# A change to a kernel

A Trainium2 kernel in raw Bass. Each change is traced through the code before it is run; then its result is given, and at the end why.

## The inputs

The reference program's inputs, by name, type and shape:

~~~text
L0_attn_a_hidden_states: float32 [2, 1024, 128]
L0_attn_a_Wq: float32 [128, 256]
L0_attn_a_Wk: float32 [128, 256]
L0_attn_a_Wv: float32 [128, 1024]
L0_attn_a_Wo: float32 [1024, 128]
L0_attn_b_rkv_w: float32 [768, 128]
L0_attn_b_out_w: float32 [128, 256]
L0_attn_b_time_decay: float32 [128]
L0_attn_b_time_first: float32 [128]
L0_attn_b_time_decay_rev: float32 [128]
L0_attn_b_time_first_rev: float32 [128]
L0_ffn_wqkv: float32 [2, 128, 1536]
L0_ffn_q_scale: float32 [2, 64]
L0_ffn_k_scale: float32 [2, 64]
L0_ffn_wo: float32 [2, 512, 128]
L0_ffn_ln_g: float32 [2, 128]
L0_ffn_ln_b: float32 [2, 128]
L0_ffn_w1: float32 [2, 128, 682]
L0_ffn_b1: float32 [2, 682]
L0_ffn_w2: float32 [2, 341, 128]
L0_ffn_b2: float32 [2, 128]
~~~

## The kernel

This version passes the check below. Parts that the changes do not touch are left out, as marked.

~~~python
import math
from contextlib import ExitStack
import numpy as np
import concourse.bass as bass
from concourse import mybir
B, N, D = 2, 1024, 128
P = 128
NT = N // P
TOK = B * N
CH = 512
NCH = TOK // CH
LN_EPS = 1e-5
AH, AF, AV = 16, 16, 64
HG = 4
# ... lines 15 to 17 left out
DEPTH, HEADS, DH, WIN = 2, 8, 64, 64
INNER = HEADS * DH
HID = int(D * 4 * 2 / 3)
HC = [(c * P, min(P, HID - c * P)) for c in range(-(-HID // P))]
NG = DEPTH * NT
# ... lines 23 to 25 left out
F32 = mybir.dt.float32
# ... lines 27 to 35 left out
def shape_constants():
    ident = np.eye(P, dtype=np.float32)
    mean = np.full((P, P), 1.0 / D, np.float32)
    m, n = np.arange(P)[:, None], np.arange(P)[None, :]
    causal = (m <= n).astype(np.float32)
    weight = np.full((P, P), 2.0, np.float32)
    weight[9::9, 0] = 1.0
    for h in range(HG):
        weight[32 * h:32 * h + 27:9, 1] = 1.0
    square = np.stack([ident, ident - mean, mean, weight, causal], axis=1)
    q, k = np.arange(WIN)[:, None], np.arange(WIN)[None, :]
    own = np.where(k <= q, 0.0, NEG)
    prev = np.where(k >= q, 0.0, NEG)
    none = np.full((WIN, WIN), NEG)
    mask = np.zeros((P, NT, P), np.float32)
    for t in range(NT):
        mask[:WIN, t] = np.concatenate([own, prev if t else none], axis=1)
        mask[WIN:, t] = np.concatenate([prev, own], axis=1)
    half = np.arange(0, DH, 2, dtype=np.float32)
    inv_freq = (1.0 / np.float32(10000.0) ** (half / np.float32(DH))).astype(np.float32)
    t = np.arange(N, dtype=np.float32)
    freqs = (t[:, None] * inv_freq[None, :]).astype(np.float32)
    freqs = np.concatenate([freqs, freqs], axis=-1).astype(np.float64)
    base = ((half + 0.4 * DH) / (1.4 * DH)).astype(np.float32)
    power = ((t - N // 2) / float(WIN // 2)).astype(np.float32)
    scale = base[None, :].astype(np.float64) ** power[:, None].astype(np.float64)
    scale = np.concatenate([scale, scale], axis=-1)
    sign = np.where(np.arange(DH) < DH // 2, -1.0, 1.0)
    cos, sin = np.cos(freqs), np.sin(freqs) * sign
    rot = np.stack([cos * scale * QK_SCALE, cos / scale, sin * scale * QK_SCALE, sin / scale])
    rot = rot.reshape(4, NT, P, DH).transpose(2, 0, 1, 3).astype(np.float32)
    return (np.ascontiguousarray(square), np.ascontiguousarray(mask.astype(mybir.dt.np(BF16))),
            ident.astype(mybir.dt.np(BF16)), np.ascontiguousarray(rot))
def build(nc, t_in, out):
    nc.disable_value_cache = True
    ctx = ExitStack()
    with ctx:
        def sem(name):
            return ctx.enter_context(nc.semaphore(name))
        def at_least(eng, s, value):
            if isinstance(value, int) and value <= 0:
                return
            eng.wait_ge(s, value)
        bank = ctx.enter_context(nc.psum_tensor("bank", [P, 8, CH], F32))
        ps = [bank[:, i, :] for i in range(8)]
        def sb(name, shape, dt=F32, stack=None):
            return (stack or ctx).enter_context(nc.sbuf_tensor(name, shape, dt))
        xT = sb("xT", [P, B, N])
        y0 = sb("y0", [P, B, 1 + N])
        square = sb("square", [P, 5, P])
        identB = sb("identB", [P, P], BF16)
        ident, centre, mean, weight, causal = (square[:, k, :] for k in range(5))
        cols = sb("cols", [P, COLS])
        eps_col = sb("eps_col", [P, 3])
        ln_sqr = sb("ln_sqr", [P, 2, CH])
        ln_inv = sb("ln_inv", [P, 2, CH])
        wqkv = sb("wqkv", [P, DEPTH, 3 * INNER])
        mask = sb("mask", [P, NT, P], BF16)
        rot = sb("rot", [P, DEPTH, 4, NT, DH])
        gains = sb("gains", [P, 2, DEPTH, DH])
        dram = nc.dram_tensor("parts_dram", [2, 3, AH * AF, TOK], BF16, kind="Internal").ap()
        ld_x, ld_const = sem("ld_x"), sem("ld_const")
        ld_tab, ld_qkv, tab_done = sem("ld_tab"), sem("ld_qkv"), sem("tab_done")
        set_up, x_turned, x_in = sem("set_up"), sem("x_turned"), sem("x_in")
        ln_added, ln_centred, ln_squared = sem("ln_added"), sem("ln_centred"), sem("ln_squared")
        ln_var, ln_logged, ln_scaled, ln_done = (sem("ln_var"), sem("ln_logged"), sem("ln_scaled"),
                                                 sem("ln_done"))
        st = sem("stored")
        def y0_chunk(c):
            b, h = divmod(c * CH, N)
            return y0[:, b, 1 + h:1 + h + CH]
# ... lines 107 to 109 left out
        def ln_tensor(pe, n):
            base = NCH * n
# ... lines 112 to 114 left out
            for c in range(NCH):
# ... lines 116 to 119 left out
            variance(NCH - 1)
        def ln_scalar(act, n):
            base = NCH * n
            act.preload_act_table_set(EXP_SET)
            def inverse(c):
                act.wait_ge(ln_var, base + c + 1)
                if c >= 2:
                    act.wait_ge(ln_done, base + c - 1)
# ... lines 128 to 132 left out
            for c in range(NCH):
# ... lines 134 to 137 left out
                if c >= 1:
                    inverse(c - 1)
            inverse(NCH - 1)
        def ln_vector(dve, n):
            if n == 2:
                add_stream(dve)
            for c in range(NCH):
                dve.wait_ge(ln_scaled, NCH * n + c + 1)
                dve.tensor_tensor(y0_chunk(c), ps[4 + c][:, :], ln_inv[:, c % 2, :], ALU.mult)\
                    .then_inc(ln_done, 1)
            dve.wait_ge(ln_done, NCH * (n + 1))
        def normalise(n, eng):
            {nc.tensor: ln_tensor, nc.scalar: ln_scalar, nc.vector: ln_vector}[eng](eng, n)
        def add_stream(dve):
            for c in range(NCH):
                dve.tensor_tensor(x_chunk(c), x_chunk(c), y0_chunk(c), ALU.add).then_inc(ln_added, 1)
        y_done = sem("y_done")
        a_x = sem("a_x")
        r_x = sem("r_x")
        x_ready = [lambda e, c: e.wait_ge(x_in, c + 1),
                   lambda e, c: e.wait_ge(a_x, 2 * B * NHG),
                   lambda e, c: e.wait_ge(ln_added, c + 1),
                   lambda e, c: e.wait_ge(r_x, c + 1)]
        def load_first(sp):
            for c in range(NCH):
                sp.dma_start(x_tok[:, 4 * c:4 * c + 4, :],
                             t_in["x"].rearrange("b (t p) d -> p (b t) d", p=P)[:, 4 * c:4 * c + 4, :])\
                    .then_inc(ld_x, 16)
                if c == 0:
                    sp.dma_start(square[:, :, :], t_in["square"]).then_inc(ld_const, 16)
                    sp.dma_start(identB[:, :], t_in["identB"]).then_inc(ld_const, 16)
                    sp.dma_start(cols[:, :], t_in["cols"]).then_inc(ld_const, 16)
        def load_tables(sp):
            sp.dma_start(rot[:, 0], t_in["rot"]).then_inc(ld_tab, 16)
            sp.dma_start(rot[:, 1], t_in["rot"]).then_inc(ld_tab, 16)
            sp.dma_start(mask[:, :, :], t_in["mask"]).then_inc(ld_tab, 16)
            for l in range(DEPTH):
                for k, name in enumerate(("q_scale", "k_scale")):
                    sp.dma_start(gains[:, k, l, :], t_in[name][l:l + 1, :].to_broadcast([P, DH]))\
                        .then_inc(ld_tab, 16)
            sp.dma_start(wqkv[:, :, :], t_in["wqkv"].rearrange("l p n -> p l n")).then_inc(ld_qkv, 16)
        def set_constants(pool):
            pool.memset(eps_col[:, 0:1], LN_EPS).then_inc(set_up, 1)
            pool.memset(eps_col[:, 1:2], 0.5 * math.log(SS_SHIFT)).then_inc(set_up, 1)
            pool.memset(eps_col[:, 2:3], 1.0).then_inc(set_up, 1)
            pool.memset(y0[:, :, 0:1], 0.0).then_inc(set_up, 1)
        def scale_tables(pool):
            pool.wait_ge(ld_tab, 16 * (3 + 2 * DEPTH))
            HF = DH // 2
            for l in range(DEPTH):
                for k in range(2):
                    for i, lo, hi, g0 in ((k, 0, DH, 0), (2 + k, 0, HF, HF), (2 + k, HF, DH, 0)):
                        t_ = rot[:, l, i, :, lo:hi]
                        pool.tensor_tensor(t_, t_, gains[:, k, l, g0:g0 + hi - lo].unsqueeze(1)
                                           .to_broadcast([P, NT, hi - lo]), ALU.mult).then_inc(tab_done, 1)
        def turn_input(pe):
            pe.wait_ge(ld_const, 48)
            pe.wait_ge(ld_x, 16 * NCH)
            for c in range(NCH):
# ... lines 197 to 199 left out
        def copy_input(act):
            act.wait_ge(set_up, 4)
            for c in range(NCH):
                act.wait_ge(x_turned, c + 1)
                act.copy(x_chunk(c), ps[c][:, :]).then_inc(x_in, 1)
        with ExitStack() as s0:
            x_tok = sb("x_tok", [P, TOK // P, D], stack=s0)
        start = dict(load_first=load_first, load_tables=load_tables, set_constants=set_constants,
                     scale_tables=scale_tables, turn_input=turn_input, copy_input=copy_input)
        linear_attention(nc, t_in, sb, sem, bank, ps, dram, xT, y0, ident, causal, weight, eps_col,
                         a_x, at_least, y0_chunk, ln_done, lambda eng: normalise(0, eng), start)
        F = ffn_sems(sem)
        def run_ffn(call, n):
            ffn(nc, t_in, sb, ps, F, call, y0, y_done, ident, centre, mean, identB, eps_col, cols, at_least,
                wqkv, mask, rot, ld_tab, ld_qkv, tab_done,
                lambda eng: normalise(n, eng))
        run_ffn(0, 1)
        rwkv(nc, t_in, sb, sem, bank, ps, xT, y0, cols, r_x,
             lambda eng: normalise(2, eng), lambda eng, c: eng.wait_ge(ln_done, 2 * NCH + c + 1))
        run_ffn(1, 3)
        store_out(nc, sb, sem, ps, out, xT, ident, st, add_stream,
                  lambda e, c: e.wait_ge(ln_added, NCH + c + 1))
def store_out(nc, sb, sem, ps, out, xT, ident, st, add_stream, x_ready):
    turned, copied = sem("out_turned"), sem("out_copied")
    with ExitStack() as stack:
        o_tok = sb("o_tok", [P, TOK // P, D], stack=stack)
        with nc.Block() as block:
            @block.tensor
            def _(pe):
                for c in range(NCH):
# ... lines 230 to 235 left out
            def _(act):
                for c in range(0, NCH, 2):
# ... lines 238 to 241 left out
            def _(dve):
                add_stream(dve)
                for c in range(1, NCH, 2):
# ... lines 245 to 247 left out
            def _(sp):
                for c in range(NCH):
# ... lines 250 to 252 left out
                sp.wait_ge(st, 16 * NCH)
def linear_attention(nc, t_in, sb, sem, bank, ps, parts, xT, y0, ident, causal, weight, eps_col,
                     a_x, at_least, y0_chunk, ln_done, normalise, start):
    NV = AV + 1
    XF, XE, REACH = 1 + AF, 1 + AF + (1 + AF) // 2, 1 + (1 + AF) // 2
    XM, REST = P // REACH, 32
    PARTS_OF = ((0, XM), (XM, XF))
    PAIR, HALF = 2, P // 2
# ... lines 261 to 286 left out
    with ExitStack() as stack:
        def s(name, shape, dt=F32):
            return sb(name, shape, dt, stack)
# ... lines 290 to 304 left out
        def project_tokens(pe, b, v, at):
            t, r = divmod(v, 3)
            moving = wqk[:, :, :].rearrange("p a n -> p (a n)") if r == 0 else wv[:, (r - 1) * CH:r * CH]
            pe.matmul(at, y0[:, b, 1 + t * P:1 + (t + 1) * P], moving, start=True, stop=True).then_inc(tok_proj, 1)
        def take_tokens(eng, b, v, at):
            t, r = divmod(v, 3)
            eng.wait_ge(tok_proj, UNITS_B * b + v + 1)
            done = tok_by_act if eng is nc.scalar else tok_by_dve
            if r == 0:
                dst = x_ext[:, t].rearrange("p a h f -> p (a h) f")[:, :, 1:XF]
                src = at.rearrange("p (h f) -> p h f", f=AF)
                if eng is nc.scalar:
                    eng.activation(dst, src, ACT.Copy, scale=0.5).then_inc(done, 1)
                else:
                    eng.tensor_scalar(dst, src, 0.5, None, ALU.mult).then_inc(done, 1)
            else:
                copy = eng.copy if eng is nc.scalar else eng.tensor_copy
                copy(values[:, t, 8 * (r - 1):8 * r, 0:AV], at.rearrange("p (h e) -> p h e", h=8)).then_inc(done, 1)
        def tokens_taken(eng, b, v):
            n = b * UNITS_B + v
            eng.wait_ge((tok_by_act, tok_by_dve)[n % 2], n // 2 + 1)
# ... lines 326 to 329 left out
        def features(eng, main, rest_, x, done):
            lead = [list(d) for d in x.ap][:-1]
            for out, (lo, hi) in zip((main, rest_), PARTS_OF):
                own = x[:, :, lo:hi].unsqueeze(3).to_broadcast([P, HG, hi - lo, REACH])
                reach = bass.AP(tensor=x.tensor, offset=x.offset + lo, ap=[*lead, [1, hi - lo], [1, REACH]])
                out = out[:, :, 0:(hi - lo) * REACH].rearrange("p h (i d) -> p h i d", d=REACH)
                last = eng.tensor_tensor(out, own, reach, ALU.mult)
            last.then_inc(done, 1)
        with ExitStack() as early:
            part = sb("part", [P, 4, 3, 2, CH], BF16, early)
            rest = sb("rest", [P, 2, CH], F32, early)
            NQK = 4 * NCH
            with nc.Block() as block:
                @block.sync
                def _(sp):
# ... lines 345 to 351 left out
                    sp.dma_start(wqk[:, 0, :], t_in["a_wq"]).then_inc(ld_w, 16)
                    sp.dma_start(wqk[:, 1, :], t_in["a_wk"]).then_inc(ld_w, 16)
                    sp.dma_start(wv[:, :], t_in["a_wv"]).then_inc(ld_w, 16)
# ... lines 355 to 364 left out
                def _(pool):
                    start["set_constants"](pool)
                    pool.memset(values[:, :, :, AV:NV], 1.0).then_inc(ones_in, 1)
                    for at in (0, XF):
                        pool.memset(x_ext[:, :, :, :, at:at + 1], 1.0).then_inc(ones_in, 1)
# ... lines 370 to 372 left out
                def _(pe):
                    start["turn_input"](pe)
                    normalise(pe)
                    pe.wait_ge(ld_w, 48)
                    pe.wait_ge(ln_done, NCH)
# ... lines 378 to 381 left out
                    for u in range(NQK):
                        c, g = divmod(u, 4)
                        at_least(pe, r1_done, u - 3)
# ... lines 385 to 390 left out
                def _(act):
# ... lines 392 to 395 left out
                    normalise(act)
# ... lines 397 to 409 left out
                def _(dve):
# ... lines 411 to 414 left out
                    normalise(dve)
                    for u in range(NQK):
                        dve.wait_ge(p1_done, u + 1)
                        at_least(dve, p3_done, u - 1)
# ... lines 419 to 427 left out
        wo = s("a_wo", [P, AH * AV // P, D])
# ... lines 429 to 447 left out
        with nc.Block() as block:
            @block.sync
            def _(sp):
                sp.dma_start(wo[:, :, :], t_in["a_wo"].rearrange("(c p) n -> p c n", p=P)).then_inc(ld_wo, 16)
# ... lines 452 to 457 left out
            def _(pool):
                def key_features(n):
                    s_, j, hg = place(n)
                    if j == NT - 1:
                        return
                    b = s_ // NHG
                    pool.wait_ge(x_wrapped, b * NT + j + 1)
                    made = keys_with(n) - 1
                    at_least(pool, updated, made - 1)
# ... lines 467 to 479 left out
            def _(pe):
                def scores(n):
                    s_, j, hg = place(n)
                    if j == 0:
                        pe.wait_ge(stacked[s_ % 2], (s_ // 2 + 1) * (16 * 2 * len(PAIRS)))
                    at_least(pe, squared, n - 1)
                    for h in range(HG):
                        last = pe.matmul(score_bank[n % 2][:, h * P:(h + 1) * P],
                                         k_stack[0:KROWS, s_ % 2, h, j * P:(j + 1) * P],
                                         q_stack[0:KROWS, s_ % 2, h, j * P:(j + 1) * P],
                                         start=True, stop=True, skip_group_check=True)
                    last.then_inc(scored, 1)
                def own_tile(n):
                    s_, j, hg = place(n)
                    pe.wait_ge(masked, n + 1)
                    at_least(pe, y_out, n)
                    for h in range(HG):
                        for r in range(0, P, HALF):
                            last = pe.matmul(y_of(h)[r:r + HALF], sq_diag[:, n % 2, h, r:r + HALF],
                                             values[:, j, hg * HG + h, :],
                                             start=(h % PAIR == 0), stop=(j == 0), skip_group_check=True)
                    if j == 0:
                        last.then_inc(y_summed, 1)
                def earlier_tiles(n):
                    s_, j, hg = place(n)
# ... lines 505 to 509 left out
                    side = i % 2
                    st = state[:, (keys_with(n - 1) - 1) % 2]
                    for h in range(HG):
                        for r in range(0, P, HALF):
                            pe.matmul(y_of(h)[r:r + HALF], f_main[:, side, h, r:r + HALF], st[:, h, :],
                                      start=False, stop=False, skip_group_check=True)
                    pe.wait_ge(f_rest_out, i)
                    for r in range(0, P, HALF):
                        for p in range(PAIR):
                            rows = slice(p * HALF, (p + 1) * HALF)
                            last = pe.matmul(bank[r:r + HALF, 2 + p, 0:PAIR * NV], f_rest[rows, side, r:r + HALF],
                                             st[rows, HG:HG + PAIR, :].rearrange("p h e -> p (h e)"),
                                             start=False, stop=True, skip_group_check=True)
                    last.then_inc(y_summed, 1)
                def update(n):
                    s_, j, hg = place(n)
# ... lines 526 to 529 left out
                    at_least(pe, state_out, made)
                    for h in range(HG):
                        for r in range(0, P, HALF):
                            pe.matmul(state_bank[r:r + HALF, h * NV:(h + 1) * NV],
                                      feat_k[:, made % 2, h, r:r + HALF], values[:, j, hg * HG + h, :],
                                      start=(j == 0 and h == 0), stop=(j == NT - 2), skip_group_check=True)
                    for h in range(HG):
                        at = (HG + h % PAIR) * NV
                        last = pe.matmul(state_bank[REST * h:REST * (h + 1), at:at + NV],
                                         rest_k[:, made % 2, h, :], values[:, j, hg * HG + h, :],
                                         start=False, stop=(j == NT - 2), skip_group_check=True)
                    last.then_inc(updated, 1)
                def turn_features(n):
# ... lines 543 to 546 left out
                    at_least(pe, f_main_out, i - 1)
# ... lines 548 to 550 left out
                    at_least(pe, f_rest_out, i - 1)
                    at_least(pe, y_copied, n - 2)
                    pe.transpose(rest_at, rest_q[:, i % 2].rearrange("p h f -> p (h f)"), ident).then_inc(f_rest_turned, 1)
                def turn_y(n):
# ... lines 555 to 557 left out
                    at_least(pe, y_copied, n)
# ... lines 559 to 561 left out
                def output(g, c):
                    if g < 0:
                        return
                    s_, half = divmod(g, 2)
                    if c == 0:
                        pe.wait_ge(ld_wo, 16)
                        pe.wait_ge(y_copied, s_ * NT + (half + 1) * (NT // 2))
                        at_least(pe, a_x, g)
                    last = pe.matmul(out_bank, wo[:, 2 * (s_ % NHG) + c, :],
                                     y_feat[:, c, half * CH:(half + 1) * CH], start=(c == 0), stop=(c == 1))
# ... lines 572 to 577 left out
                for n in range(ALL):
                    s_, j, hg = place(n)
# ... lines 580 to 586 left out
                    if j in (5, 6):
                        output(2 * s_, j - 5)
                    if j in (1, 2):
                        output(2 * s_ - 1, j - 1)
                    if n == ALL // B - 1:
                        pe.wait_ge(y_out, n + 1)
                        pe.wait_ge(f_main_out, queries_with(n))
                        pe.wait_ge(a_x, 2 * s_ + 1)
# ... lines 595 to 604 left out
            def _(act):
                def take_state(n):
                    s_, j, hg = place(n)
# ... lines 608 to 620 left out
                def take_rest(n):
# ... lines 622 to 625 left out
                    at_least(act, y_turned, n - 1)
                    act.activation(f_rest[:, i % 2], rest_at, ACT.Copy, scale=weight[:, 1:2]).then_inc(f_rest_out, 1)
                def square(n):
# ... lines 629 to 631 left out
                    at_least(act, masked, n - 1)
                    act.activation(sq[:, n % 2], score_bank[n % 2].rearrange("p (h n) -> p h n", h=HG),
                                   ACT.Square, bias=eps_col[:, 2:3], scale=0.25).then_inc(squared, 1)
                def copy_y(n):
                    if n < 0:
                        return
                    s_, j, hg = place(n)
                    act.wait_ge(y_turned, n + 1)
                    at_least(act, heads_out, 2 * (s_ - 1) + j // (NT // 2) + 1)
# ... lines 641 to 655 left out
            def _(dve):
                def mask_own(n):
# ... lines 658 to 660 left out
                    at_least(dve, y_summed, n - 1)
                    dve.scalar_tensor_tensor(sq_diag[:, n % 2], sq[:, n % 2], 1.0,
                                             causal.unsqueeze(1).to_broadcast([P, HG, P]),
                                             ALU.add, ALU.mult).then_inc(masked, 1)
                def query_features(n):
                    if n >= ALL or n % NT == 0:
                        return
                    s_, j, hg = place(n)
                    i = queries_with(n)
                    dve.wait_ge(x_wrapped, s_ // NHG * NT + j + 1)
                    at_least(dve, f_rest_turned, i - 2)
                    x = x_ext[:, j, 0, hg * HG:(hg + 1) * HG, :]
                    features(dve, feat_q[:, i % 2], rest_q[:, i % 2], x, fq_in)
                def normalise_tile(n):
# ... lines 675 to 681 left out
                    at_least(dve, y_turned, n - 1)
                    dve.tensor_tensor(y_tok[:, n % 2].rearrange("p (a h e) -> p a h e", a=2, h=PAIR),
                                      yb[:, :, :, 0:AV], zr.unsqueeze(3).to_broadcast([P, 2, PAIR, AV]), ALU.mult)\
                        .then_inc(y_out, 1)
                def add_heads(g):
                    s_, half = divmod(g, 2)
                    dve.wait_ge(heads_out, g + 1)
                    dst = xT[:, s_ // NHG, half * CH:(half + 1) * CH]
# ... lines 690 to 693 left out
                for n in range(ALL):
                    s_, j, hg = place(n)
# ... lines 696 to 699 left out
                    if j == 7:
                        add_heads(2 * s_)
                    if j == 3 and s_:
                        add_heads(2 * s_ - 1)
# ... lines 704 to 709 left out
def ffn_sems(sem):
    names = """ld_wo ld_w1 ld_w2 set_up h_in qk_done qkv_done qk_squared v_out v_mixed_0 v_mixed_1 ss_in ss_clipped ss_log
        qk_inv qk_rotated qk_summed qk_normed qk_turned q_out k_out sim_done max_done exp_done sum_inv p_normed
# ... lines 713 to 715 left out
def ffn(nc, t_in, sb, ps, S, call, y0, y_done, ident, centre, mean, identB, eps_col, cols, at_least,
        wqkv, mask, rot, ld_tab, ld_qkv, tab_done, normalise):
    G0 = call * NG
    with ExitStack() as stack:
        def s(name, shape, dt=F32):
            return sb(f"{name}_{call}", shape, dt, stack)
        y1 = s("y1", [P, B, 1 + N])
        wo = s("wo", [P, INNER // P, D])
        w1 = s("w1", [P, 2 * HID])
        w2 = s("w2", [P, len(HC), D])
# ... lines 726 to 754 left out
        sim_bank = ps[3:5]
# ... lines 756 to 759 left out
        def slots(eng, stage):
# ... lines 761 to 764 left out
            with eng.Fori(2, NG // 2) as pair:
                stage(eng.snap(pair * 2), 0, True, True, True, True)
                stage(eng.snap(pair * 2 + 1), 1, True, True, True, True)
# ... lines 768 to 770 left out
        def run(on, *calls):
            if on:
                for f, *args in calls:
                    f(*args)
        def known(eng, value):
            return value if isinstance(value, int) else eng.snap(value)
        def cap(value, most):
            return min(value, most) if isinstance(value, int) else value
        def w(eng, name, value):
            total = G0 * PER[name] + value
            at_least(eng, S[name], total)
        PER = dict(h_in=2, qk_done=4, qkv_done=2, qk_squared=4, v_out=2, v_mixed_0=16, v_mixed_1=16, ss_in=2, ss_clipped=2, ss_log=2,
                   qk_inv=2, qk_rotated=2, qk_summed=2, qk_normed=2, qk_turned=4, q_out=2, k_out=2, sim_done=4,
                   max_done=4, exp_done=4, sum_inv=2, p_normed=2, p_turned=4, p_out_lo=2, p_out_hi=2, pv_done=2,
                   o_out_0=1, o_out_1=1, wo_done=1, mid_done=1, h2_in=2, centred=1, squared=1, var_done=1,
                   var_log=1, var_inv=1, normed=1, affine=1, hid_mm=3, gelu_done=3, hid_done=3, w2_done=1)
        def mixed(eng, g, par):
            if isinstance(g, int) and g < 0:
                return
            w(eng, f"v_mixed_{par}", g * 16 + (32 if par == 0 else 16))
        with nc.Block() as block:
            @block.sync
            def _(sp):
                def load_wo(l):
                    sp.dma_start(wo[:, :, :], t_in["wo"][l].rearrange("(c p) n -> p c n", p=P))\
                        .then_inc(S["ld_wo"], 16)
                def load_w1(l):
                    sp.dma_start(w1[:, :], t_in["w1"][l]).then_inc(S["ld_w1"], 16)
                def load_w2(l):
                    full = HID // P
                    sp.dma_start(w2[:, 0:full, :], t_in["w2"][l, 0:full * P, :]
                                 .rearrange("(c p) n -> p c n", p=P)).then_inc(S["ld_w2"], 16)
                    sp.dma_start(w2[0:HC[-1][1], full, :], t_in["w2"][l, full * P:HID, :]).then_inc(S["ld_w2"], 16)
# ... lines 804 to 806 left out
                def stage(g, par):
                    w(sp, "v_out", 2 * g + 2)
                    w(sp, "pv_done", 2 * g - 2)
                    for rows, src in ((slice(0, WIN), par), (slice(WIN, P), 1 - par)):
                        sp.dma_start(v_mix[rows, par], v_nat[rows, src]).then_inc(S[f"v_mixed_{par}"], 16)
# ... lines 812 to 830 left out
            def _(pe):
                def stage(g, par, on1, on2, on3, on4):
                    if on2:
                        g2, par2 = g - 1, 1 - par
                    if on3:
                        g3, par3 = g - 2, par
                    if on4:
                        g4 = g - 3
                    if on1:
                        layer1 = known(pe, g // NT * (3 * INNER))
                    def project(b, parts=(0, 1, 2)):
                        if b == 0:
                            w(pe, "h_in", 2 * g + 2)
                        if 0 in parts:
                            w(pe, "qk_rotated", 2 * g + b)
                        for k in parts:
# ... lines 847 to 852 left out
                                    w(pe, "hid_done", 3 * g - 6)
                            last = pe.matmul(bank[:, :], h[:, par, b, :],
                                             wqkv_flat[:, bass.ds(layer1 + k * INNER, INNER)],
                                             start=True, stop=True)
                            last.then_inc(S["qkv_done" if k == 2 else "qk_done"], 1)
                    def similar(b):
                        t = g2 % NT
                        w(pe, "q_out", 2 * g2 + b + 1)
                        w(pe, "k_out", 2 * g2 + b + 1)
                        off = t * P
                        w(pe, "exp_done", 4 * g2 + 2 * b)
                        for half in range(2):
                            pe.matmul(sim_bank[half][:, :].rearrange("p (h n) -> p h n", h=4), identB[:, :],
                                      mask.rearrange("p t n -> p (t n)")[:, bass.ds(off, P)].unsqueeze(1)
                                      .to_broadcast([P, 4, P]),
                                      start=True, stop=False, skip_group_check=True)
                        for hh in range(4):
                            o = hh * P
                            q, k_, kp = qT[:, par2, b, hh], kT[:, par2, b, hh], kT[:, 1 - par2, b, hh]
                            for half in range(2):
                                rows, bank = slice(half * DH, half * DH + DH), sim_bank[half]
                                pe.matmul(bank[0:WIN, o:o + WIN], q[rows, 0:WIN], k_[rows, 0:WIN],
                                          start=False, stop=False, skip_group_check=True)
                                pe.matmul(bank[WIN:P, o:o + P], q[rows, WIN:P], k_[rows, 0:P],
                                          start=False, stop=True, skip_group_check=True)
                                last = pe.matmul(bank[0:WIN, o + WIN:o + P], q[rows, 0:WIN], kp[rows, WIN:P],
                                                 start=False, stop=True, skip_group_check=True)
                                if hh == 3:
                                    last.then_inc(S["sim_done"], 1)
                    def turn_qk(b, m):
                        w(pe, "qk_normed", 2 * m + b + 1)
# ... lines 884 to 902 left out
                    def attend(b, m, slot):
# ... lines 904 to 907 left out
                        else:
                            w(pe, "o_out_0", m + 1)
                            if on4:
                                at_least(pe, y_done, G0 + g4 + 1)
                        for pr in range(HEADS // 2):
                            if pr == HEADS // 4:
                                w(pe, "p_out_hi", 2 * m + b + 1)
                            for half, vals in enumerate((v_mix, v_nat)):
                                for sub in range(2):
                                    hd = 2 * pr + sub
                                    last = pe.matmul(
                                        m_bank[sub * DH:(sub + 1) * DH, pr * P + half * WIN:pr * P + (half + 1) * WIN],
                                        vals[:, slot, b, hd * DH:(hd + 1) * DH],
                                        probT[:, b, hd, half * WIN:(half + 1) * WIN],
                                        start=True, stop=True, skip_group_check=True)
                        last.then_inc(S["pv_done"], 1)
                    def out_proj():
# ... lines 925 to 927 left out
                        for c in range(INNER // P):
                            last = pe.matmul(m_bank[:, 0:BP], wo[:, c, :], oT[:, par3, c].rearrange("p b n -> p (b n)"),
                                             start=(c == 0), stop=(c == INNER // P - 1), skip_group_check=True)
                        last.then_inc(S["wo_done"], 1)
                    def take_mean_off():
                        w(pe, "h2_in", 2 * g3 + 2)
                        if on1:
# ... lines 935 to 937 left out
                        pe.matmul(v_bank[:, BP:2 * BP], centre, h2[:, :, :].rearrange("p b n -> p (b n)"),
                                  start=True, stop=True, skip_group_check=True).then_inc(S["centred"], 1)
                    def variance():
                        w(pe, "squared", g3 + 1)
                        pe.matmul(v_bank[:, 0:BP], mean, c_sq[:, :], start=True, stop=True, skip_group_check=True)\
                            .then_inc(S["var_done"], 1)
                    def hidden(c):
# ... lines 945 to 954 left out
                        for k in range(2):
                            last = pe.matmul(hid_bank[c][0:m, k * BP:(k + 1) * BP],
                                             w1[:, k * HID + c0:k * HID + c0 + m], hn[:, :],
                                             start=True, stop=True, skip_group_check=True)
                        last.then_inc(S["hid_mm"], 1)
                    def down():
# ... lines 961 to 964 left out
                        for c, (c0, m) in enumerate(HC):
                            last = pe.matmul(m_bank[:, 0:BP], w2[0:m, c, :], hid[0:m, c, :],
                                             start=(c == 0), stop=(c == len(HC) - 1), skip_group_check=True)
                        last.then_inc(S["w2_done"], 1)
                    run(on1, (project, 0))
                    run(on4, *((hidden, c) for c in HORDER))
                    run(on2, (similar, 0))
                    run(on3, (turn_p, 1, g - 2))
                    run(on4, (down,))
                    run(on1, (project, 1))
                    run(on3, (attend, 1, g - 2, par))
                    run(on2, (turn_qk, 1, g - 1))
                    run(on3, (out_proj,))
                    run(on2, (similar, 1))
                    run(on3, (take_mean_off,))
                    run(on2, (turn_p, 0, g - 1))
                    run(on3, (variance,))
                    run(on1, (turn_qk, 0, g))
                    run(on2, (attend, 0, g - 1, 1 - par))
                normalise(pe)
                pe.wait_ge(ld_qkv, 16)
                pe.wait_ge(ld_tab, 16 * (3 + 2 * DEPTH))
# ... lines 987 to 989 left out
            def _(act):
                def stage(g, par, on1, on2, on3, on4):
                    if on2:
                        g2, par2 = g - 1, 1 - par
                    if on3:
                        g3, par3 = g - 2, par
                    if on4:
                        g4 = g - 3
                        cols_b1 = [known(act, g4 // NT * (2 * len(HC)) + (COL_B1 + len(HC) + c)) for c in HORDER]
# ... lines 999 to 1004 left out
                    def norms(b, g):
# ... lines 1006 to 1008 left out
                        w(act, "qk_normed", 2 * g + b - 1)
                        act.activation(qk_scale[:, b, :], ss[:, b, 2, :], ACT.Exp, scale=-0.5,
                                       bias=eps_col[:, 1:2]).then_inc(S["qk_inv"], 1)
                    def softmax(b, halves):
                        w(act, "p_turned", 4 * g2 + 2 * b - 2)
                        w(act, "sum_inv", 2 * g2 + b - 1)
                        for half in halves:
                            w(act, "max_done", 4 * g2 + 2 * b + half + 1)
                            for hh in range(4):
                                hd = 2 * hh + half
                                last = act.activation(prob[:, b, hd, :], sim_bank[half][:, hh * P:(hh + 1) * P],
                                                      ACT.Exp, bias=neg_max[:, b, half, hh:hh + 1],
# ... lines 1021 to 1047 left out
                    def gelu(i):
# ... lines 1049 to 1052 left out
                        act.activation(gel[0:m, i, :], hid_bank[c][0:m, BP:2 * BP], ACT.Gelu,
                                       bias=cols[0:m, bass.ds(cols_b1[i], 1)]).then_inc(S["gelu_done"], 1)
# ... lines 1055 to 1059 left out
                    run(on1, (square_qk, 0))
# ... lines 1061 to 1063 left out
                    run(on2, (norms, 1, g - 1))
                    run(on3, (copy_p, 1, g - 2))
                    run(on2, (softmax, 0, (0, 1)))
                    run(on1, (square_qk, 1))
                    run(on2, (copy_qk, 1, g - 1, 1 - par))
                    run(on1, (norms, 0, g))
                    run(on3, (square_centred,))
                    run(on2, (copy_p, 0, g - 1))
                    run(on3, (inverse_std,))
                    run(on2, (softmax, 1, (0, 1)))
                    run(on1, (copy_qk, 0, g, par))
                normalise(act)
                slots(act, stage)
            @block.vector
            def _(dve):
                def shifted(eng, out, buf, at, s_):
                    eng.tensor_copy(out[0:D // 2], buf[0:D // 2, :, bass.ds(at + 1, P)]).then_inc(s_, 1)
                    eng.tensor_copy(out[D // 2:D], buf[D // 2:D, :, bass.ds(at, P)]).then_inc(s_, 1)
                def stage(g, par, on1, on2, on3, on4):
                    if on2:
                        g2, par2 = g - 1, 1 - par
                    if on1:
                        at1 = known(dve, g % NT * P)
                        tab1 = known(dve, g // NT * (4 * NT * DH) + g % NT * DH)
                    if on4:
                        g4 = g - 3
                        at4 = known(dve, g4 % NT * P + 1)
                        col_g, col_b, col_b2 = (known(dve, g4 // NT + c) for c in (COL_LN_G, COL_LN_B, COL_B2))
                        cols_b1 = [known(dve, g4 // NT * (2 * len(HC)) + (COL_B1 + c)) for c in HORDER]
                    if on3:
                        g3, par3 = g - 2, par
                        at3 = known(dve, g3 % NT * P)
                        at3_1 = known(dve, at3 + 1)
                    def take_in():
                        at_least(dve, y_done, G0 + g - 3)
                        w(dve, "qkv_done", 2 * g - 2)
                        shifted(dve, h[:, par], y0, at1, S["h_in"])
                    def copy_values(b):
                        w(dve, "qkv_done", 2 * g + b + 1)
                        w(dve, "pv_done", 2 * g - 3 + b)
                        if b == 0:
                            mixed(dve, g - 1, 1 - par)
                        dve.tensor_copy(v_nat[:, par, b, :], v_bank[:, :]).then_inc(S["v_out"], 1)
                    def rotate(b, k):
                        if k == 0:
                            w(dve, "qk_turned", 4 * g + 2 * b - 2)
                        w(dve, "qk_squared", 4 * g + 2 * b + k + 1)
                        x = qk_bank[k][:, :].rearrange("p (h d) -> p h d", d=DH)
                        ra = rot_a[:, b, k * INNER:(k + 1) * INNER].rearrange("p (h d) -> p h d", d=DH)
                        rb = rot_b[:, b, k * INNER:(k + 1) * INNER].rearrange("p (h d) -> p h d", d=DH)
                        HF = DH // 2
                        def tab(i, lo, hi):
                            return rot_flat[:, bass.ds(tab1 + (i * NT * DH + lo), hi - lo)]\
                                .unsqueeze(1).to_broadcast([P, HEADS, hi - lo])
# ... lines 1118 to 1130 left out
                    def maxima(b):
                        for half in range(2):
                            w(dve, "sim_done", 4 * g2 + 2 * b + half + 1)
                            dve.tensor_reduce(neg_max[:, b, half, :],
                                              sim_bank[half][:, :].rearrange("p (h n) -> p h n", n=P),
# ... lines 1136 to 1147 left out
                    def add_attention():
                        w(dve, "wo_done", g3 + 1)
                        at = bass.ds(at3_1, P)
                        dve.tensor_tensor(y1[:, :, at], y0[:, :, at],
# ... lines 1152 to 1155 left out
                        shifted(dve, h2, y1, at3, S["h2_in"])
                    def normalise_mid():
# ... lines 1158 to 1162 left out
                        dve.tensor_scalar(hn[:, :], normed[:, :], cols[:, bass.ds(col_g, 1)],
                                          cols[:, bass.ds(col_b, 1)], ALU.mult, ALU.add).then_inc(S["affine"], 1)
                    def gate(i):
# ... lines 1166 to 1169 left out
                        m = HC[c][1]
                        dve.scalar_tensor_tensor(hid[0:m, c, :], hid_bank[c][0:m, 0:BP],
                                                 cols[0:m, bass.ds(cols_b1[i], 1)],
                                                 gel[0:m, i, :], ALU.add, ALU.mult).then_inc(S["hid_done"], 1)
                    def give_out():
                        w(dve, "h_in", cap(2 * g4 + 4, 2 * NG))
                        w(dve, "w2_done", g4 + 1)
                        at = bass.ds(at4, P)
                        dve.scalar_tensor_tensor(y0[:, :, at], m_bank[:, 0:BP].rearrange("p (b n) -> p b n", b=B),
                                                 cols[:, bass.ds(col_b2, 1)], y1[:, :, at], ALU.add, ALU.add)\
                            .then_inc(y_done, 1)
                    run(on1, (take_in,))
                    run(on4, (normalise_mid,))
                    run(on2, (norms, 1, g - 1))
                    run(on3, (invert_sums, 1, g - 2))
                    run(on1, (copy_values, 0), (rotate, 0, 0))
                    run(on4, (gate, 0), (gate, 1), (gate, 2))
                    run(on1, (rotate, 0, 1))
                    run(on2, (maxima, 0))
                    run(on4, (give_out,))
                    run(on3, (copy_p, 1, g - 2))
                    run(on1, (norms, 0, g))
                    run(on2, (invert_sums, 0, g - 1))
                    run(on3, (copy_o,))
                    run(on1, (copy_values, 1), (rotate, 1, 0))
                    run(on3, (add_attention,))
                    run(on1, (rotate, 1, 1))
                    run(on2, (copy_p, 0, g - 1), (maxima, 1))
                normalise(dve)
                dve.wait_ge(S["set_up"], 3 * (call + 1))
                dve.wait_ge(tab_done, 6 * DEPTH)
                slots(dve, stage)
            @block.gpsimd
            def _(pool):
                def stage(g, par, on1, on2, on3, on4):
                    def sum_halves(b):
                        w(pool, "qk_rotated", 2 * g + b + 1)
                        pool.tensor_tensor(rot_b[:, b, :], rot_a[:, b, :], rot_b[:, b, :], ALU.add)\
                            .then_inc(S["qk_summed"], 1)
                    def scale_qk(b, g):
                        w(pool, "qk_summed", 2 * g + b + 1)
                        w(pool, "qk_inv", 2 * g + b + 1)
                        pool.tensor_tensor(rot_a[:, b, :].rearrange("p (h d) -> p h d", d=DH),
                                           rot_b[:, b, :].rearrange("p (h d) -> p h d", d=DH),
                                           qk_scale[:, b, :].unsqueeze(2).to_broadcast([P, 2 * HEADS, DH]), ALU.mult)\
                            .then_inc(S["qk_normed"], 1)
                    def scale_probs(b, m):
                        w(pool, "sum_inv", 2 * m + b + 1)
                        pool.tensor_tensor(prob[:, b], prob[:, b],
                                           p_inv[:, b, :].unsqueeze(2).to_broadcast([P, HEADS, P]), ALU.mult)\
                            .then_inc(S["p_normed"], 1)
                    run(on3, (scale_probs, 1, g - 2))
                    run(on2, (scale_qk, 1, g - 1))
                    run(on1, (sum_halves, 0))
                    run(on2, (scale_probs, 0, g - 1))
                    run(on1, (scale_qk, 0, g), (sum_halves, 1))
                pool.memset(kT[:, 1], 0.0).then_inc(S["set_up"], 1)
                pool.memset(v_nat[:, 1], 0.0).then_inc(S["set_up"], 1)
                pool.memset(y1[:, :, 0:1], 0.0).then_inc(S["set_up"], 1)
                pool.wait_ge(S["set_up"], 3 * (call + 1))
                slots(pool, stage)
def rwkv(nc, t_in, sb, sem, bank, ps, xT, y0, cols, r_x, normalise, y_ready):
    NSEQ = 2 * B
    HALVES = N // CH
    R, K, V = range(3)
    MOST = 40.0
    def pair(k):
        return bank[:, 2 * k:2 * k + 2, :]
    home = {(K, 0): 0, (K, 1): 1, (V, 0): 2, (R, 0): 3, (R, 1): 3, (R, 2): 3, (R, 3): 3, (K, 2): 0, (V, 1): 2,
            (K, 3): 1, (V, 2): 2, (V, 3): 2}
    groups = list(home)
    names = """ld_w ld_out projected const_in max_scanned apart clipped kept_in first_in gate_in values_new values_old
        den_scanned num_scanned bot_in top_in gated log_in inv_in mixed out_done""".split()
    S = {n: sem("r_" + n) for n in names}
    with ExitStack() as stack:
        def s(name, shape, dt=F32):
            return sb("r_" + name, shape, dt, stack)
        w_in = s("w_in", [P, 6 * D])
        w_out = s("w_out", [P, 2, D])
# ... lines 1249 to 1265 left out
        def wait_projected(eng, what, q):
            eng.wait_ge(S["projected"], HALVES * (groups.index((what, q)) + 1))
        with nc.Block() as block:
            @block.sync
            def _(sp):
                sp.dma_start(w_in[:, :], t_in["r_w"]).then_inc(S["ld_w"], 16)
                sp.dma_start(w_out[:, :, :], t_in["r_out"].rearrange("(c p) n -> p c n", p=P))\
                    .then_inc(S["ld_out"], 16)
            @block.tensor
            def _(pe):
                normalise(pe)
                pe.wait_ge(S["ld_w"], 16)
                y_ready(pe, NCH - 1)
                for what, q in groups:
# ... lines 1280 to 1286 left out
                    at = (3 * d + what) * D
                    for h in range(HALVES):
                        pe.matmul(pair(home[what, q])[:, h, :], w_in[:, at:at + D],
                                  y0[:, b, 1 + h * CH:1 + (h + 1) * CH], start=True, stop=True)\
# ... lines 1291 to 1301 left out
            def _(act):
                normalise(act)
# ... lines 1304 to 1341 left out
            def _(dve):
                normalise(dve)
                def stage_a(q):
                    d, k = q % 2, in_time(K, q)
                    wait_projected(dve, K, q)
                    dve.tensor_tensor_scan(mx[:, q % 2, 1:1 + N], decay[:, d:d + 1].to_broadcast([P, N]), k,
# ... lines 1348 to 1427 left out
def _columns(inputs):
    cols = np.zeros((P, COLS), np.float32)
    for at, name in ((COL_LN_G, "L0_ffn_ln_g"), (COL_LN_B, "L0_ffn_ln_b"), (COL_B2, "L0_ffn_b2")):
        cols[:, at:at + DEPTH] = np.asarray(inputs[name]).T
    b1 = np.asarray(inputs["L0_ffn_b1"]).reshape(DEPTH, 2, HID)
# ... lines 1433 to 1436 left out
    for n, name in enumerate(("time_decay", "time_first", "time_decay_rev", "time_first_rev")):
        cols[:, COL_R + n] = np.asarray(inputs["L0_attn_b_" + name])
    return cols
def kernel(**inputs):
# ... lines 1441 to 1443 left out
    arrays = {k: np.ascontiguousarray(inputs[v]) for k, v in _NAMES.items()}
    arrays["cols"] = _columns(inputs)
    arrays["r_w"] = np.ascontiguousarray(np.asarray(inputs["L0_attn_b_rkv_w"]).T)
    arrays["r_out"] = np.ascontiguousarray(np.asarray(inputs["L0_attn_b_out_w"]).T)
    arrays.update(zip(("square", "mask", "identB", "rot"), shape_constants()))
    t_in = {k: nc.dram_tensor(f"in_{k}", a.shape, mybir.dt.from_np(a.dtype), kind="ExternalInput").ap()
            for k, a in arrays.items()}
    out = nc.dram_tensor("out", (B, N, D), F32, kind="ExternalOutput").ap()
    build(nc, t_in, out)
    r = run_bass_kernel_spmd(nc, [{f"in_{k}": a for k, a in arrays.items()}], core_ids=[0])
    return r.results[0]["out"]
~~~

## The check

Each version is built for the chip and then run in the instruction-level simulator with its race detector on. The run must end, and the outputs must be finite and agree with the reference within bounds. A version can fail by a data race, a semaphore race, a deadlock, NaN or inf, wrong values, a read of memory that it has not written, or a refusal by the build. The simulator fills memory that was never written with NaN and refuses most reads of bytes that still belong to an earlier tile. The race detector takes semaphore waits and drains, with what follows from them, as order. Queue order serves between TensorE's matmuls and transposes, except in the row-tile case below; on another engine it does not order a compute instruction's write after an earlier compute instruction's read, whatever the distance. It also counts as data races, when nothing orders them, two engines on one PSUM bank and 32-partition quadrant, reads included; two matmuls from different row tiles of one tiling mode into one bank and quadrant; and two Pool instructions in which different Q7 cores both read or both write the same 16 partitions, the cores being counted from each operand's start partition. A wait on an engine's compute instruction covers its earlier compute instructions. Most reads of SBUF or PSUM bytes last written under another tensor's name are refused, padding included.

## Change 1, to the kernel above

~~~diff
--- before.py
+++ after.py
@@ -47,10 +47,10 @@
     own = np.where(k <= q, 0.0, NEG)
     prev = np.where(k >= q, 0.0, NEG)
     none = np.full((WIN, WIN), NEG)
-    mask = np.zeros((P, NT, P), np.float32)
+    mask = np.zeros((P, 2, NT, P), np.float32)
     for t in range(NT):
-        mask[:WIN, t] = np.concatenate([own, prev if t else none], axis=1)
-        mask[WIN:, t] = np.concatenate([prev, own], axis=1)
+        mask[:WIN, 0, t] = mask[WIN:, 1, t] = np.concatenate([own, prev if t else none], axis=1)
+        mask[WIN:, 0, t] = mask[:WIN, 1, t] = np.concatenate([prev, own], axis=1)
     half = np.arange(0, DH, 2, dtype=np.float32)
     inv_freq = (1.0 / np.float32(10000.0) ** (half / np.float32(DH))).astype(np.float32)
     t = np.arange(N, dtype=np.float32)
@@ -90,7 +90,7 @@
         ln_sqr = sb("ln_sqr", [P, 2, CH])
         ln_inv = sb("ln_inv", [P, 2, CH])
         wqkv = sb("wqkv", [P, DEPTH, 3 * INNER])
-        mask = sb("mask", [P, NT, P], BF16)
+        mask = sb("mask", [P, 2, NT, P], BF16)
         rot = sb("rot", [P, DEPTH, 4, NT, DH])
         gains = sb("gains", [P, 2, DEPTH, DH])
         dram = nc.dram_tensor("parts_dram", [2, 3, AH * AF, TOK], BF16, kind="Internal").ap()
@@ -170,7 +170,7 @@
         def load_tables(sp):
             sp.dma_start(rot[:, 0], t_in["rot"]).then_inc(ld_tab, 16)
             sp.dma_start(rot[:, 1], t_in["rot"]).then_inc(ld_tab, 16)
-            sp.dma_start(mask[:, :, :], t_in["mask"]).then_inc(ld_tab, 16)
+            sp.dma_start(mask[:, :, :, :], t_in["mask"]).then_inc(ld_tab, 16)
             for l in range(DEPTH):
                 for k, name in enumerate(("q_scale", "k_scale")):
                     sp.dma_start(gains[:, k, l, :], t_in[name][l:l + 1, :].to_broadcast([P, DH]))\
@@ -862,10 +862,14 @@
                         off = t * P
                         w(pe, "exp_done", 4 * g2 + 2 * b)
                         for half in range(2):
-                            pe.matmul(sim_bank[half][:, :].rearrange("p (h n) -> p h n", h=4), identB[:, :],
-                                      mask.rearrange("p t n -> p (t n)")[:, bass.ds(off, P)].unsqueeze(1)
-                                      .to_broadcast([P, 4, P]),
-                                      start=True, stop=False, skip_group_check=True)
+                            for side in range(2):
+                                rows = slice(side * WIN, side * WIN + WIN)
+                                to = rows if half == 0 else slice((1 - side) * WIN, (1 - side) * WIN + WIN)
+                                pe.matmul(sim_bank[half][to, :].rearrange("p (h n) -> p h n", h=4),
+                                          identB[rows, rows],
+                                          mask.rearrange("p a t n -> p (a t n)")[rows, bass.ds(off + half * NT * P, P)]
+                                          .unsqueeze(1).to_broadcast([WIN, 4, P]),
+                                          start=True, stop=False, skip_group_check=True)
                         for hh in range(4):
                             o = hh * P
                             q, k_, kp = qT[:, par2, b, hh], kT[:, par2, b, hh], kT[:, 1 - par2, b, hh]
~~~

### Trace

1. The hunks in order.
 - Hunk 1: the host array `mask` grows from `[P, NT, P]` to `[P, 2, NT, P]`. Plane 1 holds the two 64-row halves swapped.
 - Hunk 2: the SBUF tensor `mask` takes the same shape in BF16.
 - Hunk 3: the load slices four dimensions, with the same increment on `ld_tab`.
 - Hunk 4, in `similar(b)`: each full 128-row mask matmul per `half` becomes two 64-row matmuls. They read `identB[rows, rows]` and `mask[rows, ...]` and write `sim_bank[half][to, :]`, that is, `ps[3]` or `ps[4]`.

2. Hunk 1, values. `mask[:WIN, 0, t] = mask[WIN:, 1, t] = ...` assigns a 64 by 128 block to two 64 by 128 slots.
 - For t = 0 the block is `[own, none]`; for t = 1 to 7 it is `[own, prev]`.
 - The other block, `[prev, own]`, goes to rows 64.. of plane 0 and rows 0..63 of plane 1.
 - All 128 × 2 × 8 × 128 elements are assigned. Plane 0 equals the old table. This closes on the two assignment lines.

3. Hunk 2, space. `NT * P * 2` bytes was 2,048 per partition and is now 4,096. Growth is 2 KiB; the full total cannot be formed because many `s` lines are left out.

4. Hunk 3, load. `sp.dma_start(mask[:, :, :, :], t_in["mask"])` has matching shapes on both sides, since `t_in` takes its shape from the array.
 - The number of DMAs on `ld_tab` stays 2 + 1 + 4 = 7, which matches `16 * (3 + 2 * DEPTH)` = 112.
 - TensorE waits with `pe.wait_ge(ld_tab, 16 * (3 + 2 * DEPTH))` before its stages, so both planes are written before the first read. `identB` is loaded in `load_first` and covered by `pe.wait_ge(ld_const, 48)` in the first block. No unwritten read arises.

5. Hunk 4, index arithmetic. The flattened view is `p (a t n)`, 2,048 columns long. With `off = t * P`, plane 0 covers off 0..896 and plane 1 covers 1024..1920, each 128 wide. The last slice ends at 1920 + 128 = 2048, inside the tensor. `half * NT * P` is 0 or 1024, as needed.

6. Hunk 4, placement of each matmul.
 - half 0, side 0: rows 0:64, `to` 0:64, bank 3. Row tile 0, column tile 0.
 - half 0, side 1: rows 64:128, `to` 64:128, bank 3. Row tile 64, column tile 64.
 - half 1, side 0: rows 0:64, `to` 64:128, bank 4. Row tile 0, column tile 64.
 - half 1, side 1: rows 64:128, `to` 0:64, bank 4. Row tile 64, column tile 0.
 Operand legality: stationary `identB[rows, rows]` is 64 by 64 BF16, and moving is 64 by 4 by 128 = 512 columns, one PSUM bank. Both start at the same partition, 0 or 64, and outputs start at 0 or 64. The partition starts fit what the Trainium skill states in its TensorE page, where the row position comes from the operands' SBUF start and the column position from the output's PSUM start.

7. Do the values land right? For half 1, side 0, plane 1 rows 0:64 hold `[prev, own]`, which belongs to output partitions 64:128, and `to` is 64:128. Side 1 puts `[own, prev]` into 0:64. Each `start=True` clears `has_written` on the bank's two written quadrants only, so side 1 leaves side 0's bits alone. All four quadrants of each bank are cleared and set before accumulation, if program order holds. As arithmetic the split is right.

8. Do the two mask matmuls of one half collide? In bank 3, side 0 uses quadrants 0 and 1, and side 1 uses quadrants 2 and 3. They come from different row tiles but go to different quadrants. The same holds in bank 4. This pair closes on `to`.

9. Do the mask matmuls collide with the score matmuls that follow? The score operands use `rows = slice(half * DH, half * DH + DH)`, so half 0 always runs from row tile 0 and half 1 from row tile 64. Each score matmul has K = 64 and M = 64, the same 64 by 64 mode as the new mask matmuls.
 - Bank 3, quadrants 0 and 1: mask from row tile 0; scores `bank[0:WIN, ...]` from row tile 0. Same row tile, so queue order serves.
 - Bank 3, quadrants 2 and 3: mask (half 0, side 1) from row tile 64; score `bank[WIN:P, o:o + P]` with `q[rows, WIN:P]`, `rows` 0:64, from row tile 0. Different row tiles, same bank and quadrants, same bytes.
 - Bank 4, quadrants 0 and 1: mask (half 1, side 1) from row tile 64; scores from row tile 64. Same.
 - Bank 4, quadrants 2 and 3: mask (half 1, side 0) from row tile 0; score `bank[WIN:P, ...]` with `rows` 64:128 from row tile 64. Different again.

10. Does anything order those pairs? First trip, b = 0, hh = 0. The queue reads:
 - mask bank 3 (tile 0,0), mask bank 3 (64,64), mask bank 4 (0,64), mask bank 4 (64,0);
 - score half 0 (0,0), score half 0 (0,64), score half 0 previous-window (0,0);
 - score half 1 (64,0), score half 1 (64,64), and so on.
 All of `similar`'s waits, on `q_out`, `k_out` and `exp_done`, stand before the first mask matmul. None of the mask matmuls increments a semaphore, and there is no wait between the second mask matmul and the second score matmul. No 128-row matmul sits between them either. Chaining through same-row-tile order does not help: the tile at row 64 chains to the bank 4 mask at (64,0), and never to a row-0 instruction.

11. Does in-order start and end of matmuls save the pair? The TensorE page describes matmuls as starting and completing in program order, but the PSUM page of the Trainium skill says different row tiles may not access one PSUM bank at the same time, that software must synchronise them, and that two such writes into one bank and quadrant raise a collision. The check likewise excepts row tiles from queue order. So the pair in bank 3, quadrants 2 and 3, is unordered: a write with `start=True` against an accumulating write on the same bytes.

12. Was the old form subject to this? The removed matmul read `identB[:, :]` with K = 128 and M = 128, the full array mode, so it was not another row tile of the 64 by 64 mode. The split itself creates the hazard. For comparison, `f_rest[rows, ...]` in `earlier_tiles` sends row tile p to bank `2 + p`, keeping one row tile per bank.

13. Remaining places. Of the readers of `sim_bank`, `maxima` waits on `sim_done`, which is incremented by the last hh = 3 score matmul of each half, and `softmax` waits on `max_done`, which `maxima` increments. The count per call stays two per b, since the new matmuls carry no increment. For half 0 that last matmul is from row tile 0, so the row-64 mask write precedes it in the queue; whatever the wait on `sim_done` covers, the pair of step 10 stands. No deadlock is introduced.

14. Weighing. Values, offsets, loads and counts all hold up. The fault is certain on every pass through `similar`, for both b and in both banks: mask writes at tiles (64,64) in bank 3 and (0,64) in bank 4 meet scores from the other row tile with nothing in between. A build refusal for space is only a small possibility. The forecast is a data race on PSUM, first in bank 3, quadrants 2 and 3, at the first `similar(0)`.

Verdict before the run: it fails with a data race (chance of passing: 5 in 100).

### Result

The version was refused by the build.

~~~text
AssertionError: matmul with a register-addressed operand needs every operand at partition 0; lhsT starts at partition 64
  line 766, in slots: stage(eng.snap(pair * 2), 0, True, True, True, True)
  line 975, in stage: run(on2, (similar, 0))
  line 774, in run: f(*args)
  line 868, in similar: pe.matmul(sim_bank[half][to, :].rearrange("p (h n) -> p h n", h=4),
~~~

## Why change 1 failed

Another version passed the same check. Against the failing version (the hunks that bear on the fault; 10 others are left out):

~~~diff
--- before.py
+++ after.py
@@ -862,14 +867,10 @@
                         off = t * P
                         w(pe, "exp_done", 4 * g2 + 2 * b)
                         for half in range(2):
-                            for side in range(2):
-                                rows = slice(side * WIN, side * WIN + WIN)
-                                to = rows if half == 0 else slice((1 - side) * WIN, (1 - side) * WIN + WIN)
-                                pe.matmul(sim_bank[half][to, :].rearrange("p (h n) -> p h n", h=4),
-                                          identB[rows, rows],
-                                          mask.rearrange("p a t n -> p (a t n)")[rows, bass.ds(off + half * NT * P, P)]
-                                          .unsqueeze(1).to_broadcast([WIN, 4, P]),
-                                          start=True, stop=False, skip_group_check=True)
+                            pe.matmul(sim_bank[half][:, :].rearrange("p (h n) -> p h n", h=4), identB[:, :],
+                                      mask.rearrange("p t n -> p (t n)")[:, bass.ds(off, P)].unsqueeze(1)
+                                      .to_broadcast([P, 4, P]),
+                                      start=True, stop=False, skip_group_check=True)
                         for hh in range(4):
                             o = hh * P
                             q, k_, kp = qT[:, par2, b, hh], kT[:, par2, b, hh], kT[:, 1 - par2, b, hh]
~~~

The builder's message states the rule: a matmul with a register-addressed operand needs every operand at partition 0.

Inside `with eng.Fori(2, NG // 2) as pair:` the stage number is `eng.snap(pair * 2)`, a register value. It flows through `g2, par2 = g - 1, 1 - par`, `t = g2 % NT` and `off = t * P` into the moving operand's `bass.ds(off + half * NT * P, P)`, so each mask matmul in the loop is register-addressed.

With `side` = 0 and `half` = 0, `rows` and `to` are 0:64 and all operands start at partition 0. With `side` = 1, `rows` is `slice(64, 128)`, so `identB[rows, rows]` starts at partition 64, as the message says. The likely instance is `half` = 0, `side` = 1, the first such call.

The repair returns to one matmul per half with `identB[:, :]`, `sim_bank[half][:, :]` and all mask rows. Only the mask column remains in a register and every operand starts at partition 0. This cures the refusal by removing the form the builder rejects.

The score matmuls with `rows` at 64 stay legal because `par2`, `b` and `hh` are Python integers, so those addresses are static.

On a chip. The build refuses this version, so no program exists and nothing reaches a chip.

The trace in hindsight. Step 6 went wrong. It closed operand legality on partition starts of 0 and 64, quoting `identB[rows, rows]`, without asking whether an address was held in a register. Step 5 ran `off` through 0 to 896 as plain integers. The printed `stage(eng.snap(pair * 2), 0, True, True, True, True)` and `bass.ds(off + half * NT * P, P)` show a runtime offset beside a start partition of 64. The contrast was also printed: each register-addressed matmul shown in the passing kernel, such as the one with `bass.ds(layer1 + k * INNER, INNER)`, covers all partitions from 0.

Step 14 kept a refusal open only for space, and called the race certain and first, though a build refusal comes before any run. The race of steps 9 to 11, different row tiles in one bank and quadrant, was not run. The passing version does not have that pair, since its mask matmul covers all 128 rows.

To carry over. When a TensorE matmul inside a runtime loop is split by rows, check whether any operand's address comes from a register. If one does, this builder wants every operand, the stationary one included, to start at partition 0.
